# Ordering of the score-tile reuse and the transpose on VectorE in a two-layer attention kernel with hand-placed semaphores

A Trainium2 kernel in raw Bass, reviewed for correctness before it was run.

## The reference

~~~python
import numpy as np
import jax
import jax.numpy as jnp
def _softmax(x, axis=-1):
    return jax.nn.softmax(x, axis=axis)
def _gelu(x):
    return jax.nn.gelu(x, approximate=True)
def _silu(x):
    return jax.nn.silu(x)
def _sigmoid(x):
    return jax.nn.sigmoid(x)
def _layernorm(x, axis=-1, eps=1e-05):
    m = jnp.mean(x, axis=axis, keepdims=True)
    v = jnp.var(x, axis=axis, keepdims=True)
    return (x - m) / jnp.sqrt(v + eps)
def _scatter_add(tgt, idx, src, axis=0):
    return tgt.at[idx].add(src)
def _segment_sum(src, seg, n):
    return jax.ops.segment_sum(src, seg, n)
kernel_name = 'mk_adj_preln_d2_adj_r2_afdf91'
def setup_inputs(seed: int=0):
    np.random.seed(seed)
    _w = jnp.asarray
    def _rec_inputs():
        import jax
        import jax.numpy as jnp
        _gk = jax.random.key(seed)
        x = -0.0001538 + 1 * jax.random.normal(jax.random.fold_in(_gk, 1), (16, 512, 384), jnp.float32)
        _w = (1.0 + jnp.arange(512, dtype=jnp.float32)) ** (-0.5)
        _w = _w / _w.mean()
        _pij = jnp.clip(0.015625 * _w[:, None] * _w[None, :], 0.0, 1.0)
        _a = jax.random.uniform(jax.random.fold_in(_gk, 2), (16, 512, 512)) < _pij
        _af = _a.astype(jnp.float32)
        _af = _af * jax.random.uniform(jax.random.fold_in(_gk, 3), (16, 512, 512), jnp.float32, 0.05, 0.999992)
        adj = _af
        return (x, adj)
    x, adj = _rec_inputs()
    def _L0_gnn_setup():
        import jax, jax.numpy as jnp
        import numpy as np
        B, N, D, H = (8, 512, 384, 12)
        HD = D // H
        def _split_heads(x):
            b, n, _ = x.shape
            return x.reshape(b, n, H, HD).transpose(0, 2, 1, 3)
        key = jax.random.key(seed)
        ks = jax.random.split(key, 10)
        input_graph = jax.random.normal(ks[0], (B, N, D), dtype=jnp.float32)
        u = jax.random.uniform(ks[1], (B, N, N), dtype=jnp.float32)
        keep = jax.random.uniform(ks[2], (B, N, N)) < 0.15
        adj = jnp.where(keep, u, 0.0)
        s = 1.0 / np.sqrt(D)
        Wq = jax.random.normal(ks[3], (D, D), dtype=jnp.float32) * s
        bq = jnp.zeros((D,), dtype=jnp.float32)
        Wk = jax.random.normal(ks[4], (D, D), dtype=jnp.float32) * s
        bk = jnp.zeros((D,), dtype=jnp.float32)
        Wv = jax.random.normal(ks[5], (D, D), dtype=jnp.float32) * s
        bv = jnp.zeros((D,), dtype=jnp.float32)
        beta = jnp.asarray(0.1, dtype=jnp.float32)
        return {'input_graph': input_graph, 'adj': adj, 'Wq': Wq, 'bq': bq, 'Wk': Wk, 'bk': bk, 'Wv': Wv, 'bv': bv, 'beta': beta}
    _L0_gnn_all = _L0_gnn_setup()
    _L0_gnn_in = {k: v for k, v in _L0_gnn_all.items() if k in ('Wq', 'bq', 'Wk', 'bk', 'Wv', 'bv', 'beta')}
    del _L0_gnn_all
    def _L1_gnn_setup():
        import jax, jax.numpy as jnp
        import numpy as np
        NUM_HEADS = 12
        HIDDEN = 384
        HEAD = HIDDEN // NUM_HEADS
        B, N = (16, 256)
        key = jax.random.key(seed)
        ks = jax.random.split(key, 9)
        s = 0.02
        return {'x': jax.random.normal(ks[0], (B, N, HIDDEN), jnp.float32), 'spatial_encoding': jax.random.normal(ks[1], (B, N, N), jnp.float32), 'edge_encoding': jax.random.normal(ks[2], (B, N, N), jnp.float32), 'Wq': jax.random.normal(ks[3], (HIDDEN, HIDDEN), jnp.float32) * s, 'Wk': jax.random.normal(ks[4], (HIDDEN, HIDDEN), jnp.float32) * s, 'Wv': jax.random.normal(ks[5], (HIDDEN, HIDDEN), jnp.float32) * s, 'bv': jax.random.normal(ks[6], (HIDDEN,), jnp.float32) * s, 'Wo': jax.random.normal(ks[7], (HIDDEN, HIDDEN), jnp.float32) * s, 'bo': jax.random.normal(ks[8], (HIDDEN,), jnp.float32) * s}
    _L1_gnn_all = _L1_gnn_setup()
    _L1_gnn_in = {k: v for k, v in _L1_gnn_all.items() if k in ('Wq', 'Wk', 'Wv', 'bv', 'Wo', 'bo')}
    del _L1_gnn_all
    return {'x': x, 'adj': adj, 'L0_gnn_Wq': _L0_gnn_in['Wq'], 'L0_gnn_bq': _L0_gnn_in['bq'], 'L0_gnn_Wk': _L0_gnn_in['Wk'], 'L0_gnn_bk': _L0_gnn_in['bk'], 'L0_gnn_Wv': _L0_gnn_in['Wv'], 'L0_gnn_bv': _L0_gnn_in['bv'], 'L0_gnn_beta': _L0_gnn_in['beta'], 'L1_gnn_Wq': _L1_gnn_in['Wq'], 'L1_gnn_Wk': _L1_gnn_in['Wk'], 'L1_gnn_Wv': _L1_gnn_in['Wv'], 'L1_gnn_bv': _L1_gnn_in['bv'], 'L1_gnn_Wo': _L1_gnn_in['Wo'], 'L1_gnn_bo': _L1_gnn_in['bo']}
def reference(x, adj, L0_gnn_Wq, L0_gnn_bq, L0_gnn_Wk, L0_gnn_bk, L0_gnn_Wv, L0_gnn_bv, L0_gnn_beta, L1_gnn_Wq, L1_gnn_Wk, L1_gnn_Wv, L1_gnn_bv, L1_gnn_Wo, L1_gnn_bo):
    import jax
    import jax.numpy as jnp
    def _L0_gnn_ref(input_graph, adj, Wq, bq, Wk, bk, Wv, bv, beta):
        import jax, jax.numpy as jnp
        import numpy as np
        B, N, D, H = (8, 512, 384, 12)
        HD = D // H
        def _split_heads(x):
            b, n, _ = x.shape
            return x.reshape(b, n, H, HD).transpose(0, 2, 1, 3)
        q = _split_heads(input_graph @ Wq + bq)
        k = _split_heads(input_graph @ Wk + bk)
        v = _split_heads(input_graph @ Wv + bv)
        scores = jnp.einsum('bhqd,bhkd->bhqk', q, k) / jnp.sqrt(jnp.asarray(HD, input_graph.dtype))
        adj_e = adj[:, None, :, :]
        scores = scores + beta * adj_e
        scores = jnp.where(adj_e > 0, scores, jnp.asarray(-9000000000000000.0, scores.dtype))
        probs = jax.nn.softmax(scores, axis=-1)
        out = jnp.einsum('bhqk,bhkd->bhqd', probs, v)
        return out.transpose(0, 2, 1, 3).reshape(input_graph.shape[0], input_graph.shape[1], D)
    def _L1_gnn_ref(x, spatial_encoding, edge_encoding, Wq, Wk, Wv, bv, Wo, bo):
        import jax, jax.numpy as jnp
        import numpy as np
        NUM_HEADS = 12
        HIDDEN = 384
        HEAD = HIDDEN // NUM_HEADS
        B, N = (16, 256)
        b, n, h = x.shape
        scale = jnp.asarray(HIDDEN, x.dtype) ** (-0.5)
        q = (x @ Wq.T).reshape(b, n, NUM_HEADS, HEAD)
        k = (x @ Wk.T).reshape(b, n, NUM_HEADS, HEAD)
        v = (x @ Wv.T + bv).reshape(b, n, NUM_HEADS, HEAD)
        bias = (spatial_encoding + edge_encoding)[:, None]
        scores = jnp.einsum('bqhd,bkhd->bhqk', q, k) * scale + bias
        row_nonzero = jnp.any(scores != 0, axis=-1, keepdims=True)
        scores = jnp.where(row_nonzero, scores, -jnp.inf)
        p = jax.nn.softmax(scores, axis=-1)
        p = jnp.nan_to_num(p)
        out = jnp.einsum('bhqk,bkhd->bqhd', p, v).reshape(b, n, h)
        return out @ Wo.T + bo
    h = jnp.maximum(_layernorm(x, axis=-1), 0.0)
    x = x + _L0_gnn_ref(h, adj, L0_gnn_Wq, L0_gnn_bq, L0_gnn_Wk, L0_gnn_bk, L0_gnn_Wv, L0_gnn_bv, L0_gnn_beta)
    h = jnp.maximum(_layernorm(x, axis=-1), 0.0)
    x = x + _L1_gnn_ref(h, adj, adj, L1_gnn_Wq, L1_gnn_Wk, L1_gnn_Wv, L1_gnn_bv, L1_gnn_Wo, L1_gnn_bo)
    return x
_drawn_inputs = setup_inputs
def setup_inputs(seed=0):
    import zlib
    import numpy as np
    out = dict(_drawn_inputs(seed))
    spreads = {'L0_gnn_bq': (0.0, 0.698), 'L0_gnn_bk': (0.0, 2.0), 'L0_gnn_bv': (0.0, 0.1)}
    factors = {'L1_gnn_Wq': 61.904, 'L1_gnn_Wk': 62.316, 'L1_gnn_bv': 6.98, 'L1_gnn_bo': 3.32}
    for name, (base, spread) in spreads.items():
        noise = np.random.default_rng([zlib.crc32(name.encode()), seed]).standard_normal(out[name].shape)
        drawn = base * np.exp(spread * noise) if base else spread * noise
        out[name] = jnp.asarray(drawn.astype(out[name].dtype))
    for name, factor in factors.items():
        out[name] = (out[name] * factor).astype(out[name].dtype)
    return out
~~~

## The kernel before

This version failed with a data race:

~~~text
RaceCondition: Single-core race (core 0)
WRITE(s) without proper synchronization with prior op READ(s) which is DVE instruction #33, but this WRITE is only synchronized with DVE instructions through #32.
Prior Instruction I-4596 : DVE StreamTranspose wait:S[exp_done_0]>=4 out=[dt.float32@pt_set:[[16384, 128], [1, 2048]]] in=[dt.float32@s_set:[[4096, 128], [1, 2048]]]  update:S[turned_0]++1
Current Instruction I-4599 : DVE TENSOR_TENSOR_REDUCE_ADD_MIN out=[dt.float32@s_set:[[4096, 128], [1, 512]], dt.float32@nmax0_set+8:[[16, 128], [1, 1]]] in=[dt.float32@sc_set:[[2048, 128], [1, 512]], dt.float32@bias0_set+1024:[[2048, 128], [1, 512]], 300000000000000000000000000000000000000, 1] isa_opcode=174 verify=True op_name=TENSOR_TENSOR_REDUCE_ADD_MIN rd1_en=True subdim=0 shape=CustomDveShape.TTSS imm2=0.0 row=1 perf_max=0 stateful=False 
~~~

~~~python
from contextlib import ExitStack
import concourse.bass as bass
from concourse import mybir
F32 = mybir.dt.float32
F32R = mybir.dt.float32r
ACT = mybir.ActivationFunctionType
ALU = mybir.AluOpType
B, N, D, H = 16, 512, 384, 12
HD = D // H
P = 128
NT = N // P
DT = D // P
HC = P // HD
STEPS = DT
QUADS = P // HD
KB = N // HD
UNITS = HC * NT
RING = 4
PT_SLOTS = 2 * NT
COPIES = QUADS * QUADS
def chunk_ahead(c, n):
    return (c + n) // DT, (c + n) % DT
def others(c, t, layer):
    d1, a1 = chunk_ahead(c, 1)
    d0, a0 = chunk_ahead(c, -1)
    out = []
    if t == 0:
        out += [("qk", d1, 2 * a1)]
    if t == 1:
        out += [("spread", d0, a0)] if layer else []
        out += [("pv", d0, a0)]
    if t == 2:
        out += [("qk", d1, 2 * a1 + 1)]
    if t == 3 and layer:
        out += [("zero", 0, c)]
    more = {
        (0, 0): [("v", 0, 3)],
        (0, 2): [("post", -1, 0)],
        (0, 3): [("post", -1, 1), ("post", -1, 2)],
        (1, 0): [("post", -1, 3)],
        (1, 2): [("hT", 1, i) for i in range(DT)],
        (2, 2): [("v", 1, 0)],
        (2, 3): [("v", 1, 1), ("v", 1, 2)],
    }
    return out + more.get((c, t), [])
def opening():
    return [("hT", 1, i) for i in range(DT)] + [("qk", 1, 0), ("qk", 1, 1)] + [("v", 1, i) for i in range(3)]
def closing(layer):
    out = [("spread", -1, DT - 1)] if layer else []
    return out + [("pv", -1, DT - 1)] + [("post", -1, i) for i in range(NT)]
def runs(part, d):
    return not (part == "first" and d < 0 or part == "last" and d > 0)
def in_step(part, c, t, layer):
    return [x for x in others(c, t, layer) if runs(part, x[1]) and not (part == "first" and c == 0 and x[0] in ("pv", "spread"))]
def step_before(part, c, t, layer):
    if t:
        return in_step(part, c, t - 1, layer)
    if c:
        return in_step(part, c - 1, NT - 1, layer)
    if part == "first":
        return []
    return [(k, d - 1, i) for k, d, i in others(DT - 1, NT - 1, layer)]
class Ring:
    def __init__(self, layer):
        body = [x for c in range(STEPS) for t in range(NT) for x in others(c, t, layer)]
        self.slot, self.replaces = {}, {}
        held = [None] * RING
        at = 0
        for part, graph in (("opening", -1), ("first", 0), ("middle", 1), ("middle again", 2), ("last", 3), ("closing", 4)):
            items = {"opening": opening(), "closing": closing(layer)}.get(part)
            if items is None:
                items = [x for c in range(STEPS) for t in range(NT) for x in in_step(part, c, t, layer)]
            for kind, d, i in items:
                banks = range(RING) if kind == "pv" else [at % RING]
                at = 0 if kind == "pv" else at + 1
                self.slot[part, kind, d, i] = banks[0]
                self.replaces[part, kind, d, i] = [(k, g - graph, n) for k, g, n in dict.fromkeys(held[s] for s in banks if held[s])]
                for s in banks:
                    held[s] = (kind, graph + d, i)
        for (part, *item), s in list(self.slot.items()):
            if part == "middle again":
                assert self.slot["middle", *item] == s
                assert self.replaces["middle", *item] == self.replaces[part, *item]
        for part, frm in (("first", "opening"), ("middle", "middle"), ("last", "middle"), ("closing", "last")):
            for kind, d, i in others(DT - 1, NT - 1, layer):
                if (frm, kind, d, i) in self.slot:
                    self.slot.setdefault((part, kind, d - 1, i), self.slot[frm, kind, d, i])
def layer_program(nc, layer, x_in, adj, wq, wk, wv, wo, bq, bk, bv, bo, beta, x_out, mem):
    scale = float(HD) ** -0.5 if layer == 0 else float(D) ** -0.5
    masked = 2.0 ** 56
    ring = Ring(layer)
    m = mem
    per_graph = {"qk": 2 * DT, "hT": DT, "v": NT, "post": NT, "zero": DT, "spread": DT, "pv": DT}
    with ExitStack() as ctx:
        def sem(name):
            return ctx.enter_context(nc.semaphore(f"{name}_{layer}"))
        weights_in, x_loaded, adj_loaded = sem("weights_in"), sem("x_loaded"), sem("adj_loaded")
        res_loaded, x_stored, vrep_in = sem("res_loaded"), sem("x_stored"), sem("vrep_in")
        const_set, ident_cleared, small_done = sem("const_set"), sem("ident_cleared"), sem("small_done")
        scores_ready, scores_done, exp_done, turned = sem("scores_ready"), sem("scores_done"), sem("exp_done"), sem("turned")
        ready = {k: sem(f"{k}_ready") for k in per_graph}
        done = {k: sem(f"{k}_done") for k in per_graph}
        recip_dve, recip_done, keep_step, ksum_done = sem("recip_dve"), sem("recip_done"), sem("keep_step"), sem("ksum_done")
        v_added = sem("v_added")
        stats_done, mv_done, rstd_step, h_done = sem("stats_done"), sem("mv_done"), sem("rstd_step"), sem("h_done")
        hT_high, weights_high, weights_split = sem("hT_high"), sem("weights_high"), sem("weights_split")
        mask_done, bias_done, res_done, settled = sem("mask_done"), sem("bias_done"), sem("res_done"), sem("settled")
        block = ctx.enter_context(nc.Block())
        WEIGHTS = 6 if layer else 7
        def nth(kind, b, i):
            return per_graph[kind] * b + i + 1
        def settle(eng):
            eng.sem_inc(settled, 1)
        def slab(par, a, d=0):
            return (par + d + a) % 2
        def q_order(ap):
            return ap.rearrange("p (t q e) -> p q t e", q=QUADS, e=HD)
        @block.sync
        def _(sp):
            for dst, src in list(zip(m.wraw, (wq, wk, wv))) + ([(m.wo[:], wo)] if layer else []):
                sp.dma_start(dst, src.rearrange("(t p) n -> p t n", p=P)).then_inc(weights_in, 16)
            for dst, src in [(m.bvb, bv)] + ([(m.bob, bo)] if layer else []):
                sp.dma_start(dst[:], src.rearrange("(a n) -> a n", a=1).to_broadcast([P, D])).then_inc(weights_in, 16)
            if layer == 0:
                sp.dma_start(m.bq[:], bq).then_inc(weights_in, 16)
                sp.dma_start(m.bk[:], bk).then_inc(weights_in, 16)
                sp.dma_start(m.beta[:], beta.rearrange("(a n) -> a n", a=1).to_broadcast([P, 1])).then_inc(weights_in, 16)
            def load_x(b):
                sp.dma_start(m.xin[:], x_in[b].rearrange("(t p) n -> p t n", p=P)).then_inc(x_loaded, 16)
            def load_adj(b, par):
                sp.dma_start(m.bias[par][:], adj[b].rearrange("(t p) n -> p t n", p=P)).then_inc(adj_loaded, 16)
            def load_residual(b):
                sp.dma_start(m.res[:], x_in[b].rearrange("(t p) n -> p t n", p=P)).then_inc(res_loaded, 16)
            def store(b):
                if layer:
                    sp.wait_ge(done["post"], nth("post", b, NT - 1))
                else:
                    sp.wait_ge(res_done, NT * (b + 1))
                settle(sp)
                sp.dma_start(x_out[b].rearrange("(t p) n -> p t n", p=P), m.res[:]).then_inc(x_stored, 16)
            def replicate(part, b, c):
                if c == 0:
                    sp.wait_ge(v_added, NT * (b + 1))
                    settle(sp)
                if part != "first":
                    sp.wait_ge(ready["pv"], nth("pv", b - 1, c))
                settle(sp)
                for n in range(QUADS):
                    for to in range(QUADS):
                        dst = m.vrep[HD * to:HD * (to + 1), c, :, :].rearrange("p (i n) e -> p n i e", n=QUADS)[:, n]
                        sp.dma_start(dst, m.v[HD * n:HD * (n + 1), :, P * c:P * (c + 1)]).then_inc(vrep_in, 16)
            def body(part, b, par):
                if runs(part, 1):
                    sp.wait_ge(ready["hT"], nth("hT", b, DT - 1))
                    settle(sp)
                    load_x(b + 1)
                    sp.wait_ge(bias_done, NT * (b + 1))
                    settle(sp)
                    if part != "first":
                        sp.wait_ge(scores_done, UNITS * DT * b)
                    settle(sp)
                    load_adj(b + 1, 1 - par)
                for c in range(STEPS):
                    replicate(part, b, c)
                if part != "first":
                    store(b - 1)
                    sp.wait_ge(x_stored, 16 * b)
                    settle(sp)
                    load_residual(b)
            load_x(0)
            load_adj(0, 0)
            load_residual(0)
            body("first", 0, 0)
            with sp.Fori(0, (B - 2) // 2) as pair:
                body("middle", pair * 2 + 1, 1)
                body("middle", pair * 2 + 2, 0)
            body("last", B - 1, (B - 1) % 2)
            store(B - 1)
            sp.wait_ge(x_stored, 16 * B)
        @block.tensor
        def _(pe):
            halves = [(t, x, y) for t in range(DT) for x, y in ((0, 0), (0, 1), (1, 0))]
            def scores(b, d, a, t, par, opens=False):
                s = DT * (b + d) + a
                if t == 0:
                    pe.wait_ge(done["qk"], nth("qk", b + d, 2 * a + 1))
                if not opens:
                    pe.wait_ge(scores_done, UNITS * s + HC * t)
                at = slab(par, a, d)
                for j in range(HC):
                    rows = slice(HD * j, HD * (j + 1))
                    mm = nc.tensor.matmul(m.sc[:, j, :], m.q[rows, at, P * t:P * (t + 1)], m.k[rows, at, :], start=True, stop=True)
                mm.then_inc(scores_ready, 1)
            def item(part, kind, d, i, b, par):
                g = b + d
                to = m.ring[:, ring.slot[part, kind, d, i], :]
                for k0, d0, i0 in ring.replaces[part, kind, d, i]:
                    pe.wait_ge(done[k0], nth(k0, b + d0, i0))
                if kind == "hT":
                    pe.wait_ge(h_done, NT * (g + 1))
                    for t in range(NT):
                        mm = nc.tensor.transpose(to[:, P * t:P * (t + 1)], m.xin[:, t, P * i:P * (i + 1)], m.ident[:])
                if kind == "qk":
                    pe.wait_ge(done["hT"], nth("hT", g, DT - 1))
                    w, a = (m.wq, m.wk)[i % 2], i // 2
                    for n, (t, x, y) in enumerate(halves):
                        mm = nc.tensor.matmul(to, w[y][:, t, P * a:P * (a + 1)], m.hT[x][:, t, :], start=n == 0, stop=n == 3 * DT - 1)
                if kind == "v":
                    for n, (t, x, y) in enumerate(halves):
                        mm = nc.tensor.matmul(to[:, 0:D], m.hT[x][:, t, P * i:P * (i + 1)], m.wv[y][:, t, :], start=n == 0, stop=n == 3 * DT - 1)
                if kind == "zero":
                    at = slab(par, i, d)
                    pe.wait_ge(ksum_done, DT * g + i + 1)
                    for t in range(NT):
                        mm = nc.tensor.matmul(to[:, HC * t:HC * (t + 1)], m.q[:, at, P * t:P * (t + 1)], m.ksum[:, at, :], start=True, stop=True)
                if kind == "spread":
                    pe.wait_ge(recip_done, DT * g + i + 1)
                    for t in range(NT):
                        for j in range(HC):
                            mm = nc.tensor.matmul(to[HD * j:HD * (j + 1), P * t:P * (t + 1)],
                                                  m.recip[(par + d) % 2][:, t, HC * i + j:HC * i + j + 1].to_broadcast([P, HD]),
                                                  m.ident[:], start=True, stop=True)
                if kind == "pv":
                    s = DT * g + i
                    at = slab(par, i, d)
                    pe.wait_ge(vrep_in, 16 * COPIES * (s + 1))
                    pe.wait_ge(turned, NT * (s + 1))
                    settle(pe)
                    for kb in range(KB):
                        for quad in range(QUADS):
                            rows = slice(HD * quad, HD * (quad + 1))
                            for j in range(HC):
                                mm = nc.tensor.matmul(m.ring[HD * j:HD * (j + 1), quad, 0:P], m.vrep[rows, i, kb, HD * j:HD * (j + 1)],
                                                      m.pt[rows, NT * at:NT * (at + 1), N * j + HD * kb:N * j + HD * (kb + 1)],
                                                      start=kb == 0, stop=kb == KB - 1)
                if kind == "post":
                    if i == 0:
                        pe.wait_ge(done["pv"], DT * (g + 1))
                    for t in range(DT):
                        o = m.oT[:, t, P * i:P * (i + 1)]
                        if layer:
                            mm = nc.tensor.matmul(to[:, 0:D], o, m.wo[:, t, :], start=t == 0, stop=t == DT - 1)
                        else:
                            mm = nc.tensor.transpose(to[:, P * t:P * (t + 1)], o, m.ident[:])
                mm.then_inc(ready[kind], 1)
            def body(part, b, par):
                for c in range(STEPS):
                    for t in range(NT):
                        if t + 1 < NT:
                            scores(b, 0, c, t + 1, par)
                        else:
                            d1, a1 = chunk_ahead(c, 1)
                            if runs(part, d1):
                                scores(b, d1, a1, 0, par)
                        for kind, d, i in in_step(part, c, t, layer):
                            item(part, kind, d, i, b, par)
            pe.wait_ge(const_set, m.consts)
            for kind, d, i in opening():
                if kind == "qk" and i == 0:
                    pe.wait_ge(weights_in, 16 * WEIGHTS)
                    pe.wait_ge(weights_split, 3)
                item("opening", kind, d, i, -1, 1)
            scores(0, 0, 0, 0, 0, opens=True)
            body("first", 0, 0)
            with pe.Fori(0, (B - 2) // 2) as pair:
                body("middle", pair * 2 + 1, 1)
                body("middle", pair * 2 + 2, 0)
            body("last", B - 1, (B - 1) % 2)
            for kind, d, i in closing(layer):
                item("closing", kind, d, i, B, B % 2)
        @block.vector
        def _(dve):
            def scores(part, b, c, t, par):
                s = DT * b + c
                at = slab(par, c)
                if t == 0 and layer and not (part == "first" and c < 2):
                    dve.wait_ge(recip_done, s - 1)
                if c == 0 and t == 0:
                    dve.wait_ge(bias_done, NT * (b + 1))
                dve.wait_ge(scores_ready, NT * s + t + 1)
                settle(dve)
                for j in range(HC):
                    nc.vector.tensor_tensor_reduce(out=m.s[:, t % 2, N * j:N * (j + 1)], in0=m.sc[:, j, :], in1=m.bias[par][:, t, :],
                                                   scale=1.0, scalar=3.0e38, op0=ALU.add, op1=ALU.min,
                                                   accum_out=m.nmax[at][:, t, j:j + 1]).then_inc(scores_done, 1)
            def turn(part, b, c, t, par):
                s = DT * b + c
                dve.wait_ge(exp_done, UNITS * s + HC * (t + 1))
                if t == 0 and not (part == "first" and c < 2):
                    dve.wait_ge(ready["pv"], s - 1)
                nc.vector.transpose(out=m.pt[:, NT * slab(par, c) + t, :], in_=m.s[:, t % 2, :]).then_inc(turned, 1)
            def recip(b, c, par):
                s = DT * b + c
                nc.vector.reciprocal(m.recip[par][:, :, HC * c:HC * (c + 1)], m.sums[slab(par, c)][:]).then_inc(recip_dve, 1)
            def item(part, kind, d, i, b, par):
                g = b + d
                frm = m.ring[:, ring.slot[part, kind, d, i], :]
                if kind == "hT":
                    dve.wait_ge(hT_high, nth("hT", g, i))
                    nc.vector.scalar_tensor_tensor(out=m.hT[1][:, i, :], in0=frm, scalar=0.0, in1=m.hT[0][:, i, :].bitcast(F32),
                                                   op0=ALU.add, op1=ALU.subtract).then_inc(done["hT"], 1)
                if kind == "zero":
                    dve.wait_ge(ready["zero"], nth("zero", g, i))
                    nc.vector.tensor_tensor(m.rowsum[slab(par, i, d)][:], frm[:, 0:UNITS].rearrange("p (t j) -> p t j", t=NT),
                                            m.biassum[(par + d) % 2][:].to_broadcast([P, NT, HC]), ALU.add).then_inc(done["zero"], 1)
                if kind == "pv" and layer:
                    dve.wait_ge(ready["pv"], nth("pv", g, i))
                    dve.wait_ge(done["spread"], nth("spread", g, i))
                    nc.vector.tensor_tensor(q_order(m.oT[:, i, :]), m.ring[:, :, 0:P].rearrange("p q (t e) -> p q t e", e=HD),
                                            q_order(m.rspread[:]), ALU.mult).then_inc(done["pv"], 1)
                if kind == "post":
                    dve.wait_ge(ready["post"], nth("post", g, i))
                    if layer:
                        if i == 0:
                            dve.wait_ge(res_done, g + 1)
                        nc.vector.tensor_tensor(m.res[:, i, :], frm[:, 0:D], m.res[:, i, :], ALU.add).then_inc(done["post"], 1)
                    else:
                        if i >= 2:
                            dve.wait_ge(res_done, NT * g + i - 1)
                        nc.vector.tensor_tensor(m.onorm[:, i % 2, :].rearrange("p (h e) -> p h e", h=H),
                                                frm[:, 0:D].rearrange("p (h e) -> p h e", h=H),
                                                m.recip[(par + d) % 2][:, i, :].rearrange("p (h o) -> p h o", o=1).to_broadcast([P, H, HD]),
                                                ALU.mult).then_inc(done["post"], 1)
            def stats(g, opens, tiles):
                if tiles[0] == 0:
                    dve.wait_ge(x_loaded, 16 * (g + 1))
                for t in tiles:
                    nc.vector.bn_stats(m.stats[:, t, :], m.xin[:, t, :]).then_inc(stats_done, 1)
            def aggregate(g, opens):
                if not opens:
                    dve.wait_ge(h_done, NT * g)
                dve.wait_ge(stats_done, NT * (g + 1))
                settle(dve)
                for t in range(NT):
                    nc.vector.bn_aggr(m.mv[:, t, :], m.stats[:, t, :]).then_inc(mv_done, 1)
            def body(part, b, par):
                for c in range(STEPS):
                    d0, a0 = chunk_ahead(c, -1)
                    for t in range(NT):
                        scores(part, b, c, t, par)
                        for kind, d, i in step_before(part, c, t, layer):
                            item(part, kind, d, i, b, par)
                        if t:
                            turn(part, b, c, t - 1, par)
                        elif not (part == "first" and c == 0):
                            turn("first" if part == "first" else "middle", b + d0, a0, NT - 1, (par + d0) % 2)
                            recip(b + d0, a0, (par + d0) % 2)
                        if runs(part, 1):
                            if (c, t) == (0, 2):
                                stats(b + 1, False, (0, 1))
                            if (c, t) == (0, 3):
                                stats(b + 1, False, (2, 3))
                            if (c, t) == (1, 0):
                                aggregate(b + 1, False)
            dve.wait_ge(const_set, m.consts)
            stats(0, True, range(NT))
            aggregate(0, True)
            if layer == 0:
                dve.wait_ge(weights_in, 16 * WEIGHTS)
                nc.vector.tensor_scalar(m.nbeta[:], m.beta[:], -1.0, None, ALU.mult).then_inc(small_done, 1)
                nc.vector.tensor_scalar(m.bqs[:], m.bq[:], -scale, None, ALU.mult).then_inc(small_done, 1)
            for n, w in enumerate((m.wq, m.wk, m.wv)):
                dve.wait_ge(weights_high, n + 1)
                nc.vector.scalar_tensor_tensor(out=w[1][:], in0=m.wraw[n], scalar=0.0, in1=w[0][:].bitcast(F32),
                                               op0=ALU.add, op1=ALU.subtract).then_inc(weights_split, 1)
            for i in range(DT):
                item("opening", "hT", 1, i, -1, 1)
            body("first", 0, 0)
            with dve.Fori(0, (B - 2) // 2) as pair:
                body("middle", pair * 2 + 1, 1)
                body("middle", pair * 2 + 2, 0)
            body("last", B - 1, (B - 1) % 2)
            if layer:
                item("closing", "zero", -1, DT - 1, B, B % 2)
            turn("middle", B - 1, DT - 1, NT - 1, (B - 1) % 2)
            recip(B - 1, DT - 1, (B - 1) % 2)
            for kind, d, i in closing(layer):
                item("closing", kind, d, i, B, B % 2)
        @block.scalar
        def _(act):
            def exp(part, b, c, t, j, par):
                s = DT * b + c
                at = slab(par, c)
                if t == 0 and j == 0 and not (part == "first" and c < 2):
                    act.wait_ge(recip_dve, s - 1)
                act.wait_ge(scores_done, UNITS * s + HC * t + j + 1)
                tile = m.s[:, t % 2, N * j:N * (j + 1)]
                nc.scalar.activation(tile, tile, ACT.Exp, bias=m.nmax[at][:, t, j:j + 1], scale=-1.0,
                                     accum_out=m.sums[at][:, t, j:j + 1]).then_inc(exp_done, 1)
            def relu(g, tiles):
                if tiles[0] == 0:
                    act.wait_ge(rstd_step, 4 * (g + 1))
                for t in tiles:
                    nc.scalar.activation(m.xin[:, t, :], m.xin[:, t, :], ACT.Relu, bias=m.nmr[:, t:t + 1],
                                         scale=m.rstd[:, t:t + 1]).then_inc(h_done, 1)
            def bias(g, par, i):
                if i == 0:
                    act.wait_ge(adj_loaded, 16 * (g + 1))
                tile = m.bias[par][:, i, :]
                nc.scalar.activation(tile, tile, ACT.Copy, scale=-2.0, accum_out=m.biassum[par][:, i, :]).then_inc(bias_done, 1)
            def item(part, kind, d, i, b, par):
                g = b + d
                frm = m.ring[:, ring.slot[part, kind, d, i], :]
                if kind == "hT":
                    act.wait_ge(ready["hT"], nth("hT", g, i))
                    nc.scalar.activation(m.hT[0][:, i, :], frm, ACT.Copy).then_inc(hT_high, 1)
                if kind == "qk":
                    act.wait_ge(ready["qk"], nth("qk", g, i))
                    a = i // 2
                    to = (m.q, m.k)[i % 2][:, slab(par, a, d), :]
                    if layer == 0 and i % 2 == 0:
                        nc.scalar.activation(to, frm, ACT.Identity, bias=m.bqs[:, a:a + 1], scale=-scale).then_inc(done["qk"], 1)
                    elif layer == 0:
                        nc.scalar.activation(to, frm, ACT.Identity, bias=m.bk[:, a:a + 1]).then_inc(done["qk"], 1)
                    elif i % 2 == 0:
                        nc.scalar.activation(to, frm, ACT.Copy, scale=-scale).then_inc(done["qk"], 1)
                    else:
                        if not (part == "opening" and a == 0):
                            act.wait_ge(ksum_done, DT * g + a)
                        nc.scalar.activation(to, frm, ACT.Copy, accum_out=m.ksum1[:]).then_inc(done["qk"], 1)
                if kind == "v":
                    act.wait_ge(ready["v"], nth("v", g, i))
                    if part != "opening" and i == 0:
                        act.wait_ge(vrep_in, 16 * COPIES * DT * g)
                    nc.scalar.activation(m.v[:, i, :], frm[:, 0:D], ACT.Copy).then_inc(done["v"], 1)
                if kind == "spread":
                    act.wait_ge(ready["spread"], nth("spread", g, i))
                    if not (part == "first" and d == 0 and i == 0):
                        act.wait_ge(done["pv"], DT * g + i)
                    nc.scalar.activation(m.rspread[:], frm, ACT.Copy).then_inc(done["spread"], 1)
                if kind == "pv" and layer == 0:
                    act.wait_ge(ready["pv"], nth("pv", g, i))
                    nc.scalar.activation(q_order(m.oT[:, i, :]), m.ring[:, :, 0:P].rearrange("p q (t e) -> p q t e", e=HD),
                                         ACT.Copy).then_inc(done["pv"], 1)
            def first_ones(items):
                return [x for x in items[:1] if x[0] != "pv"]
            def body(part, b, par):
                for c in range(STEPS):
                    for t in range(NT):
                        exp(part, b, c, t, 0, par)
                        exp(part, b, c, t, 1, par)
                        before = step_before(part, c, t, layer)
                        for kind, d, i in before:
                            if (kind, d, i) not in first_ones(before):
                                item(part, kind, d, i, b, par)
                        exp(part, b, c, t, 2, par)
                        exp(part, b, c, t, 3, par)
                        if runs(part, 1):
                            if layer and (c, t) in ((0, 1), (0, 2), (0, 3), (1, 0)):
                                bias(b + 1, 1 - par, NT * c + t - 1)
                            if (c, t) == (1, 1):
                                relu(b + 1, (0, 1))
                            if (c, t) == (1, 2):
                                relu(b + 1, (2, 3))
                        for kind, d, i in first_ones(in_step(part, c, t, layer)):
                            item(part, kind, d, i, b, par)
            act.wait_ge(weights_in, 16 * WEIGHTS)
            for n, w in enumerate((m.wq, m.wk, m.wv)):
                nc.scalar.activation(w[0][:], m.wraw[n], ACT.Copy).then_inc(weights_high, 1)
            relu(0, range(NT))
            for i in range(DT):
                item("opening", "hT", 1, i, -1, 1)
            if layer:
                for i in range(NT):
                    bias(0, 0, i)
            else:
                act.wait_ge(small_done, 2)
            for kind, d, i in opening():
                if kind != "hT":
                    item("opening", kind, d, i, -1, 1)
            body("first", 0, 0)
            with act.Fori(0, (B - 2) // 2) as pair:
                body("middle", pair * 2 + 1, 1)
                body("middle", pair * 2 + 2, 0)
            body("last", B - 1, (B - 1) % 2)
            for kind, d, i in closing(layer):
                item("closing", kind, d, i, B, B % 2)
        @block.gpsimd
        def _(pool):
            def rstd(g, opens):
                n = 4 * g
                pool.wait_ge(mv_done, NT * (g + 1))
                if not opens:
                    pool.wait_ge(h_done, NT * g)
                nc.gpsimd.tensor_tensor(m.veps[:], m.mv[:, :, 1], m.eps[:], ALU.add).then_inc(rstd_step, 1)
                pool.wait_ge(rstd_step, n + 1)
                nc.gpsimd.tensor_tensor(m.rstd[:], m.veps[:], m.neghalf[:], ALU.pow).then_inc(rstd_step, 1)
                pool.wait_ge(rstd_step, n + 2)
                nc.gpsimd.tensor_tensor(m.meanr[:], m.mv[:, :, 0], m.rstd[:], ALU.mult).then_inc(rstd_step, 1)
                pool.wait_ge(rstd_step, n + 3)
                nc.gpsimd.tensor_tensor(m.nmr[:], m.meanr[:], m.negone[:], ALU.mult).then_inc(rstd_step, 1)
            def bias(g, par, i, opens=False):
                n = NT * g + i
                tile = m.bias[par][:, i, :]
                if i == 0:
                    pool.wait_ge(adj_loaded, 16 * (g + 1))
                if not (opens and i == 0):
                    pool.wait_ge(bias_done, n)
                settle(pool)
                nc.gpsimd.tensor_scalar(m.mask[:], tile, 0.0, masked, ALU.is_le, ALU.mult).then_inc(mask_done, 1)
                pool.wait_ge(mask_done, 2 * n + 1)
                nc.gpsimd.tensor_tensor(tile, tile, m.nbeta[:].to_broadcast([P, N]), ALU.mult).then_inc(mask_done, 1)
                pool.wait_ge(mask_done, 2 * n + 2)
                nc.gpsimd.tensor_tensor(tile, tile, m.mask[:], ALU.add).then_inc(bias_done, 1)
            def add_bv(g, i):
                pool.wait_ge(done["v"], nth("v", g, i))
                nc.gpsimd.tensor_tensor(m.v[:, i, :], m.v[:, i, :], m.bvb[:], ALU.add).then_inc(v_added, 1)
            def add_residual(g, i):
                if i == 0:
                    pool.wait_ge(res_loaded, 16 * (g + 1))
                pool.wait_ge(done["post"], nth("post", g, i))
                nc.gpsimd.tensor_tensor(m.res[:, i, :], m.res[:, i, :], m.onorm[:, i % 2, :], ALU.add).then_inc(res_done, 1)
            def add_bo(b):
                pool.wait_ge(res_loaded, 16 * (b + 1))
                nc.gpsimd.tensor_tensor(m.res[:], m.res[:], m.bob[:].rearrange("p (a n) -> p a n", a=1).to_broadcast([P, NT, D]),
                                        ALU.add).then_inc(res_done, 1)
            def sum_k(g, a, at):
                pool.wait_ge(done["qk"], nth("qk", g, 2 * a + 1))
                settle(pool)
                nc.gpsimd.tensor_scalar(m.ksum[:, at, :], m.headmask[:], m.ksum1[:], None, ALU.mult).then_inc(ksum_done, 1)
            def keep(b, c, par):
                s = DT * b + c
                at = slab(par, c)
                pool.wait_ge(done["zero"], s + 1)
                settle(pool)
                nc.gpsimd.tensor_scalar(m.mz[:], m.nmax[at][:], 0.0, None, ALU.is_equal).then_inc(keep_step, 1)
                nc.gpsimd.tensor_scalar(m.rz[:], m.rowsum[at][:], 0.0, None, ALU.is_equal).then_inc(keep_step, 1)
                pool.wait_ge(keep_step, 4 * s + 2)
                nc.gpsimd.tensor_tensor(m.mz[:], m.mz[:], m.rz[:], ALU.mult).then_inc(keep_step, 1)
                pool.wait_ge(keep_step, 4 * s + 3)
                settle(pool)
                nc.gpsimd.tensor_scalar(m.mz[:], m.mz[:], -1.0, 1.0, ALU.mult, ALU.add).then_inc(keep_step, 1)
                pool.wait_ge(keep_step, 4 * s + 4)
                pool.wait_ge(recip_dve, s + 1)
                r = m.recip[par][:, :, HC * c:HC * (c + 1)]
                nc.gpsimd.tensor_tensor(r, r, m.mz[:], ALU.mult).then_inc(recip_done, 1)
            def body(part, b, par):
                for c in range(STEPS):
                    d0, a0 = chunk_ahead(c, -1)
                    d1, a1 = chunk_ahead(c, 1)
                    for t in range(NT):
                        if layer and t == 0 and not (part == "first" and c == 0):
                            keep(b + d0, a0, (par + d0) % 2)
                        if layer and t == 3 and runs(part, d1):
                            sum_k(b + d1, a1, slab(par, a1, d1))
                        if (c, t) == (0, 0):
                            add_bv(b, 1)
                            add_bv(b, 2)
                        if (c, t) == (0, 1):
                            add_bv(b, 3)
                        if (c, t) == (2, 3) and runs(part, 1):
                            add_bv(b + 1, 0)
                        if runs(part, 1):
                            if (c, t) == (1, 1):
                                rstd(b + 1, False)
                            if layer == 0 and (c, t) in ((0, 2), (1, 1), (1, 2), (1, 3)):
                                bias(b + 1, 1 - par, {(0, 2): 0, (1, 1): 1, (1, 2): 2, (1, 3): 3}[c, t])
                        if layer == 0 and part != "first":
                            if (c, t) == (0, 3):
                                add_residual(b - 1, 0)
                            if (c, t) == (1, 0):
                                add_residual(b - 1, 1)
                                add_residual(b - 1, 2)
                            if (c, t) == (1, 1):
                                add_residual(b - 1, 3)
                        if layer and (c, t) == (2, 2):
                            add_bo(b)
            nc.gpsimd.memset(m.neghalf[:], -0.5).then_inc(const_set, 1)
            nc.gpsimd.memset(m.negone[:], -1.0).then_inc(const_set, 1)
            nc.gpsimd.memset(m.eps[:], 1e-5).then_inc(const_set, 1)
            nc.gpsimd.memset(m.ident[:], 0.0).then_inc(ident_cleared, 1)
            nc.gpsimd.memset(m.headmask[:], 1.0).then_inc(ident_cleared, 1)
            pool.wait_ge(ident_cleared, 2)
            nc.gpsimd.affine_select(out=m.ident[:], in_=m.ident[:], compare_op=ALU.not_equal, fill=1.0, base=0,
                                    pattern=[[-1, P]], channel_multiplier=1).then_inc(const_set, 1)
            nc.gpsimd.affine_select(out=m.headmask[:], in_=m.headmask[:], compare_op=ALU.is_ge, fill=0.0, base=0,
                                    pattern=[[-HD, HC]], channel_multiplier=1).then_inc(ident_cleared, 1)
            pool.wait_ge(ident_cleared, 3)
            nc.gpsimd.affine_select(out=m.headmask[:], in_=m.headmask[:], compare_op=ALU.is_ge, fill=0.0, base=HD - 1,
                                    pattern=[[HD, HC]], channel_multiplier=-1).then_inc(const_set, 1)
            pool.wait_ge(const_set, m.consts)
            pool.wait_ge(weights_in, 16 * WEIGHTS)
            rstd(0, True)
            if layer == 0:
                pool.wait_ge(small_done, 2)
                for i in range(NT):
                    bias(0, 0, i, opens=True)
            else:
                sum_k(0, 0, 0)
            add_bv(0, 0)
            body("first", 0, 0)
            with pool.Fori(0, (B - 2) // 2) as pair:
                body("middle", pair * 2 + 1, 1)
                body("middle", pair * 2 + 2, 0)
            body("last", B - 1, (B - 1) % 2)
            if layer:
                keep(B - 1, DT - 1, (B - 1) % 2)
            else:
                for i in range(NT):
                    add_residual(B - 1, i)
class Memory:
    def __init__(self, nc, ctx):
        def sb(name, shape, dt=F32):
            return ctx.enter_context(nc.sbuf_tensor(name, shape, dt))
        def ps(name, shape):
            return ctx.enter_context(nc.psum_tensor(name, shape, F32))
        self.consts = 5
        self.wq, self.wk, self.wv = ([sb(f"{n}{i}", [P, DT, D], F32R) for i in range(2)] for n in ("wq", "wk", "wv"))
        self.wo = sb("wo", [P, DT, D])
        self.bq, self.bqs, self.bk = sb("bq", [P, DT]), sb("bqs", [P, DT]), sb("bk", [P, DT])
        self.bvb, self.bob = sb("bvb", [P, D]), sb("bob", [P, D])
        self.beta, self.nbeta = sb("beta", [P, 1]), sb("nbeta", [P, 1])
        self.ident, self.headmask = sb("ident", [P, P]), sb("headmask", [P, HC])
        self.neghalf, self.negone, self.eps = (sb(n, [P, NT]) for n in ("neghalf", "negone", "eps"))
        self.xin, self.res = sb("xin", [P, NT, D]), sb("res", [P, NT, D])
        self.stats, self.mv = sb("stats", [P, NT, 6]), sb("mv", [P, NT, 2])
        self.veps, self.rstd, self.meanr, self.nmr = (sb(n, [P, NT]) for n in ("veps", "rstd", "meanr", "nmr"))
        self.hT = [sb(f"hT{i}", [P, DT, N], F32R) for i in range(2)]
        self.q, self.k = sb("q", [P, 2, N]), sb("k", [P, 2, N])
        self.v = sb("v", [P, NT, D])
        self.vrep = sb("vrep", [P, DT, KB, P])
        self.bias = [sb(f"bias{i}", [P, NT, N]) for i in range(2)]
        self.biassum = [sb(f"biassum{i}", [P, NT, 1]) for i in range(2)]
        self.mask = sb("mask", [P, N])
        self.rspread = self.mask
        self.s = sb("s", [P, 2, HC * N])
        self.pt = sb("pt", [P, PT_SLOTS, HC * N])
        self.wraw = [self.pt[:, i, 0:DT * D].rearrange("p (t n) -> p t n", t=DT) for i in range(3)]
        self.nmax = [sb(f"nmax{i}", [P, NT, HC]) for i in range(2)]
        self.rowsum = [sb(f"rowsum{i}", [P, NT, HC]) for i in range(2)]
        self.sums = [sb(f"sums{i}", [P, NT, HC]) for i in range(2)]
        self.mz, self.rz = sb("mz", [P, NT, HC]), sb("rz", [P, NT, HC])
        self.recip = [sb(f"recip{i}", [P, NT, H]) for i in range(2)]
        self.ksum1, self.ksum = sb("ksum1", [P, 1]), sb("ksum", [P, 2, HC])
        self.oT = sb("oT", [P, DT, N])
        self.onorm = self.wo[:, 0:2, :]
        self.sc = ps("sc", [P, HC, N])
        self.ring = ps("ring", [P, RING, N])
def two_attention_layers(nc: bass.Bass, x, adj, wq0, bq0, wk0, bk0, wv0, bv0, beta0, wq1, wk1, wv1, bv1, wo1, bo1, out):
    x1 = nc.dram_tensor("x_between", [B, N, D], F32, kind="Internal").ap()
    with ExitStack() as ctx:
        mem = Memory(nc, ctx)
        layer_program(nc, 0, x, adj, wq0, wk0, wv0, None, bq0, bk0, bv0, None, beta0, x1, mem)
        layer_program(nc, 1, x1, adj, wq1, wk1, wv1, wo1, None, None, bv1, bo1, None, out, mem)
def kernel(x, adj, L0_gnn_Wq, L0_gnn_bq, L0_gnn_Wk, L0_gnn_bk, L0_gnn_Wv, L0_gnn_bv, L0_gnn_beta,
           L1_gnn_Wq, L1_gnn_Wk, L1_gnn_Wv, L1_gnn_bv, L1_gnn_Wo, L1_gnn_bo):
    import numpy as _np
    import concourse.bacc as _bacc
    from concourse import mybir as _mybir
    from concourse.bass_utils import run_bass_kernel_spmd as _run
    def columns(a):
        return _np.asarray(a).reshape(-1, 128).T
    ins = {
        "x": x, "adj": adj,
        "wq0": L0_gnn_Wq, "bq0": columns(L0_gnn_bq), "wk0": L0_gnn_Wk, "bk0": columns(L0_gnn_bk),
        "wv0": L0_gnn_Wv, "bv0": L0_gnn_bv, "beta0": _np.asarray(L0_gnn_beta).reshape(1),
        "wq1": _np.asarray(L1_gnn_Wq).T, "wk1": _np.asarray(L1_gnn_Wk).T, "wv1": _np.asarray(L1_gnn_Wv).T,
        "bv1": L1_gnn_bv, "wo1": _np.asarray(L1_gnn_Wo).T, "bo1": L1_gnn_bo,
    }
    nc = _bacc.Bacc("TRN2", target_bir_lowering=False, num_devices=1)
    arrays, args = {}, []
    for name, a in ins.items():
        a = _np.ascontiguousarray(a)
        arrays[f"in_{name}"] = a
        args.append(nc.dram_tensor(f"in_{name}", a.shape, _mybir.dt.from_np(a.dtype), kind="ExternalInput").ap())
    out = nc.dram_tensor("out_x", (16, 512, 384), _mybir.dt.float32, kind="ExternalOutput").ap()
    two_attention_layers(nc, *args, out)
    r = _run(nc, [arrays], core_ids=[0])
    return r.results[0]["out_x"]
~~~

## The change

The score tile `m.s` has two slots. The block transpose of a slot must finish before the scores two tiles later overwrite it. The change makes `scores` wait on `turned` for that transpose. It also moves each transpose, and the reciprocal that follows the last one of a chunk, ahead of the step's other VectorE work, so the slot is released early and the new wait rarely stalls.

~~~diff
--- before.py
+++ after.py
@@ -276,8 +276,10 @@
                 if t == 0 and layer and not (part == "first" and c < 2):
                     dve.wait_ge(recip_done, s - 1)
                 if c == 0 and t == 0:
                     dve.wait_ge(bias_done, NT * (b + 1))
+                if not (part == "first" and c == 0 and t < 2):
+                    dve.wait_ge(turned, NT * s + t - 1)
                 dve.wait_ge(scores_ready, NT * s + t + 1)
                 settle(dve)
                 for j in range(HC):
                     nc.vector.tensor_tensor_reduce(out=m.s[:, t % 2, N * j:N * (j + 1)], in0=m.sc[:, j, :], in1=m.bias[par][:, t, :],
@@ -337,15 +339,15 @@
                 for c in range(STEPS):
                     d0, a0 = chunk_ahead(c, -1)
                     for t in range(NT):
                         scores(part, b, c, t, par)
-                        for kind, d, i in step_before(part, c, t, layer):
-                            item(part, kind, d, i, b, par)
                         if t:
                             turn(part, b, c, t - 1, par)
                         elif not (part == "first" and c == 0):
                             turn("first" if part == "first" else "middle", b + d0, a0, NT - 1, (par + d0) % 2)
                             recip(b + d0, a0, (par + d0) % 2)
+                        for kind, d, i in step_before(part, c, t, layer):
+                            item(part, kind, d, i, b, par)
                         if runs(part, 1):
                             if (c, t) == (0, 2):
                                 stats(b + 1, False, (0, 1))
                             if (c, t) == (0, 3):
~~~

## The check

The check is the build for the chip, then a run in the instruction-level simulator with its race detector on. The run must end, and the outputs must be finite and agree with the reference within bounds. The ways it can end:

A. it passes
B. a data race: two accesses to the same memory (SBUF, PSUM or DRAM) that nothing orders, a PSUM bank conflict among them
C. a semaphore race: a wait that different increments can meet, or an increment or clear that is not ordered with a wait and can change what the wait sees
D. deadlock or hang: instructions wait on each other for ever, whether the build finds the cycle, the simulator stops, or the run times out
E. NaN or inf turns up in an output or on the way
F. wrong values: finite, but they differ from the reference by more than the check allows
G. a read of memory that was never written or still holds another tile's data, or an access out of bounds
H. the build refuses the kernel: no space, an operand or instruction that the hardware rules do not allow, or a check of the builder such as low-precision accumulation
I. the chip stops the program with an error

## The review, before the run

Write u = NT*s + t for the running tile number.

**The repaired hazard.** `scores(u)` writes slot t%2, last read by `turn(u-2)`, which is increment u-1 of `turned`. The wait `dve.wait_ge(turned, NT * s + t - 1)` is exactly that. VectorE issues `turn(u-2)` in step u-1, so the wait can be met. The skip covers only u = 0 and 1. `turned` rises by 4 per chunk through first, middle and last, so the looped values agree.

**Deadlock from the move.** `turn(u-1)` waits `exp_done` >= HC*u. ScalarE reaches those exps after its items of `in_step(u-2)`. VectorE has already served that list in step u-1. The t == 0 wait `ready["pv"]` >= s-1 names a product that PE issues one chunk earlier. No cycle found.

**Same-engine order.** The earlier report shows that VectorE program order does not count: the write was synchronized only through the instruction just before the transpose. The Trainium skill's VectorE page also says the pipeline drain does not make a same-engine read-after-write safe. In steady state, the chain `scores_done`, exp, `exp_done` covers everything up to the previous step's scores.
- `stats`/`mv`: explicit waits. Safe.
- `hT`: through `hT_high`. Safe.
- `nmax`, `sums`: through `exp_done`, `recip_dve` and, in layer 1, `recip_done`. Safe.
- `pt`: `turned` one way, `ready["pv"]` the other. Safe.

**The end of layer 0 lacks that chain.** After the last tile VectorE runs `turn`, then `recip(B - 1, DT - 1, ...)`, then the closing posts.
- `post(15, 0)` reads all twelve heads of `m.recip[1][:, 0, :]`, including the four just written.
- Its only wait is `ready["post"]`. That leads back through `done["pv"]` and `ready["pv"]` to PE's wait on `turned`.
- `turned` comes from the transpose just before `recip`, so the reciprocal itself is not covered.
- In layer 0 only exp waits on `recip_dve`, and no exp is left.
- For earlier graphs, three more score tiles lie between `recip` and the first post.

**`onorm` at the same place.** GpSimd reads it in `add_residual`; VectorE guards the rewrite only under `if i >= 2`.
- Slots 0 and 1 of a new graph need the previous graph's tiles 2 and 3 to have been read.
- In the middle graphs `bias_done` at (0,0) supplies this, because `bias(b+1, 3)` follows `add_residual(b-1, 3)` on GpSimd.
- The last graph prepares no next bias. `post(15, 0)` needs `res_done` >= 59 and `post(15, 1)` needs 60. VectorE's last such wait, in `post(14, 3)`, was 58.
- SP's vrep copies precede its `store` wait on `res_done`, so they carry no later GpSimd order to PE.

Both closing gaps are unordered accesses, whatever the timing. The earlier run stopped at the third score tile, so it never tested them.

**Shared DMA semaphore.** Several chunks of `vrep_in` copies can be in flight together: 48 copies in the first graph, while PE waits for 256. The Trainium skill's DMA page warns about this pattern. It matters only if the detector does not take one queue as ordered.

**Other buffers.**
- `sc`: PE waits on `scores_done`. Safe.
- `ring`: every replaced item's `done` is waited on. Safe.
- `q`/`k` slabs: PE issues the next qk after the old reads. Safe.
- `m.v`: ScalarE waits for all of the previous graph's copies. Safe.
- `bias`: loads wait on `bias_done` and `scores_done`. Safe.
- PSUM: row tiles in `scores` and `pv` write different banks. Safe.

**Layout and numerics.** The 32×32 transposes, `vrep` with kb = 4i + n, and `q_order` agree on key and query numbering. Negated scores with a running min give exp(score − max). A fully masked row becomes uniform, as in the reference. The change adds no new operand form.

Least trust: the layer 0 closing posts on VectorE, against both `recip` and `onorm`.

Chances: A 15%, B 68%, C 6%, D 4%, E 1%, F 3%, G 1%, H 1%, I 1%.

Forecast: B

## The result

The version failed with a semaphore race.

~~~text
SemaphoreRace: PE (I-557) waits for semaphore $105 vrep_in_0 >= 256, which can be met by SP (I-72) (incremented it to 16), SP (I-73) (incremented it to 32), SP (I-74) (incremented it to 48), SP (I-75) (incremented it to 64), SP (I-76) (incremented it to 80), SP (I-77) (incremented it to 96), SP (I-78) (incremented it to 112), SP (I-79) (incremented it to 128), SP (I-80) (incremented it to 144), SP (I-81) (incremented it to 160), SP (I-82) (incremented it to 176), SP (I-83) (incremented it to 192), SP (I-84) (incremented it to 208), SP (I-85) (incremented it to 224), SP (I-86) (incremented it to 240), SP (I-87) (incremented it to 256) and also by SP (I-91) (incremented it to 304), SP (I-92) (incremented it to 320), SP (I-93) (incremented it to 336), SP (I-94) (incremented it to 352), SP (I-95) (incremented it to 368), SP (I-96) (incremented it to 384), SP (I-97) (incremented it to 400), SP (I-98) (incremented it to 416), SP (I-99) (incremented it to 432), SP (I-100) (incremented it to 448), SP (I-101) (incremented it to 464), SP (I-102) (incremented it to 480), SP (I-103) (incremented it to 496), SP (I-104) (incremented it to 512), SP (I-106) (incremented it to 528), SP (I-107) (incremented it to 544): on hardware the wait may pass after either.
~~~

## The repair

A later version passed the same check. Against the failing version:

~~~diff
--- before.py
+++ after.py
@@ -74,7 +74,8 @@
                 banks = range(RING) if kind == "pv" else [at % RING]
                 at = 0 if kind == "pv" else at + 1
                 self.slot[part, kind, d, i] = banks[0]
-                self.replaces[part, kind, d, i] = [(k, g - graph, n) for k, g, n in dict.fromkeys(held[s] for s in banks if held[s])]
+                self.replaces[part, kind, d, i] = [
+                    (k, g - graph, n) for k, (g, n) in sorted({h[0]: h[1:] for h in sorted(held[s] for s in banks if held[s])}.items())]
                 for s in banks:
                     held[s] = (kind, graph + d, i)
         for (part, *item), s in list(self.slot.items()):
@@ -95,7 +96,7 @@
         def sem(name):
             return ctx.enter_context(nc.semaphore(f"{name}_{layer}"))
         weights_in, x_loaded, adj_loaded = sem("weights_in"), sem("x_loaded"), sem("adj_loaded")
-        res_loaded, x_stored, vrep_in = sem("res_loaded"), sem("x_stored"), sem("vrep_in")
+        res_loaded, x_stored, vrep_in = sem("res_loaded"), sem("x_stored"), [sem(f"vrep_in_{c}") for c in range(DT)]
         const_set, ident_cleared, small_done = sem("const_set"), sem("ident_cleared"), sem("small_done")
         scores_ready, scores_done, exp_done, turned = sem("scores_ready"), sem("scores_done"), sem("exp_done"), sem("turned")
         ready = {k: sem(f"{k}_ready") for k in per_graph}
@@ -135,7 +136,7 @@
                 if layer:
                     sp.wait_ge(done["post"], nth("post", b, NT - 1))
                 else:
-                    sp.wait_ge(res_done, NT * (b + 1))
+                    sp.wait_ge(res_done, NT * (b + 1) + 2)
                 settle(sp)
                 sp.dma_start(x_out[b].rearrange("(t p) n -> p t n", p=P), m.res[:]).then_inc(x_stored, 16)
             def replicate(part, b, c):
@@ -148,7 +149,7 @@
                 for n in range(QUADS):
                     for to in range(QUADS):
                         dst = m.vrep[HD * to:HD * (to + 1), c, :, :].rearrange("p (i n) e -> p n i e", n=QUADS)[:, n]
-                        sp.dma_start(dst, m.v[HD * n:HD * (n + 1), :, P * c:P * (c + 1)]).then_inc(vrep_in, 16)
+                        sp.dma_start(dst, m.v[HD * n:HD * (n + 1), :, P * c:P * (c + 1)]).then_inc(vrep_in[c], 16)
             def body(part, b, par):
                 if runs(part, 1):
                     sp.wait_ge(ready["hT"], nth("hT", b, DT - 1))
@@ -223,7 +224,7 @@
                 if kind == "pv":
                     s = DT * g + i
                     at = slab(par, i, d)
-                    pe.wait_ge(vrep_in, 16 * COPIES * (s + 1))
+                    pe.wait_ge(vrep_in[i], 16 * COPIES * (g + 1))
                     pe.wait_ge(turned, NT * (s + 1))
                     settle(pe)
                     for kb in range(KB):
@@ -317,8 +318,9 @@
                             dve.wait_ge(res_done, g + 1)
                         nc.vector.tensor_tensor(m.res[:, i, :], frm[:, 0:D], m.res[:, i, :], ALU.add).then_inc(done["post"], 1)
                     else:
-                        if i >= 2:
-                            dve.wait_ge(res_done, NT * g + i - 1)
+                        if i == 0:
+                            dve.wait_ge(recip_dve, DT * (g + 1))
+                        dve.wait_ge(res_done, NT * g + i + 1)
                         nc.vector.tensor_tensor(m.onorm[:, i % 2, :].rearrange("p (h e) -> p h e", h=H),
                                                 frm[:, 0:D].rearrange("p (h e) -> p h e", h=H),
                                                 m.recip[(par + d) % 2][:, i, :].rearrange("p (h o) -> p h o", o=1).to_broadcast([P, H, HD]),
@@ -423,7 +425,8 @@
                 if kind == "v":
                     act.wait_ge(ready["v"], nth("v", g, i))
                     if part != "opening" and i == 0:
-                        act.wait_ge(vrep_in, 16 * COPIES * DT * g)
+                        for copied in vrep_in:
+                            act.wait_ge(copied, 16 * COPIES * g)
                     nc.scalar.activation(m.v[:, i, :], frm[:, 0:D], ACT.Copy).then_inc(done["v"], 1)
                 if kind == "spread":
                     act.wait_ge(ready["spread"], nth("spread", g, i))
@@ -567,6 +570,8 @@
                                 add_residual(b - 1, 3)
                         if layer and (c, t) == (2, 2):
                             add_bo(b)
+            if layer == 0:
+                nc.gpsimd.memset(m.onorm[:], 0.0).then_inc(res_done, 2)
             nc.gpsimd.memset(m.neghalf[:], -0.5).then_inc(const_set, 1)
             nc.gpsimd.memset(m.negone[:], -1.0).then_inc(const_set, 1)
             nc.gpsimd.memset(m.eps[:], 1e-5).then_inc(const_set, 1)
~~~

## Which parts matter

Each of these was run through the same check:

- only the part of the repair at lines 77 to 77 (from `self.replaces[part, kind, d, i] = [(k, g - graph, n) for k, g, n in di`) of the failing version: failed with a semaphore race, as before
- only the part of the repair at lines 320 to 321 (from `if i >= 2:`) of the failing version: failed with a semaphore race, as before
- the repair without its part at lines 77 to 77 (from `self.replaces[part, kind, d, i] = [(k, g - graph, n) for k, g, n in di`) of the failing version: passed the check
- the repair without its part at lines 320 to 321 (from `if i >= 2:`) of the failing version: failed with a data race ("RaceCondition: Single-core race (core 0) / WRITE(wo) without proper synchronization with prior op READ(wo) which is Pool instruction #58, but this WRITE is only synchronized with Pool instructions through #50. / Prior Instruction I-6329 :  PL TensorTensor wait:S[post_done_0]>=R[Pool_tmp_6326] out=[dt.float32@res_set:[[1536, 128], [1, 384]]] in=[dt.float32@res_set:[[1536, 128], [1, 384]], dt.float32@wo_set:[[1152, 128], [1, 384]]] op=AluOpType.add  update:S[res_done_0]++1")

## Why

**The fault.** All copies into `m.vrep` raise one semaphore: `.then_inc(vrep_in, 16)`. PE waits with `pe.wait_ge(vrep_in, 16 * COPIES * (s + 1))`, and COPIES is 4*4 = 16. For s = 0, the first `pv` item of the layer, the wait is for 256, which is meant to say that the 16 copies of chunk 0 have landed.

In `replicate`, the wait on `v_added` applies only under `if c == 0`. The wait on `ready["pv"]` applies only under `if part != "first"`. So in the first graph nothing but `settle(sp)` stands between the copies of chunks 0, 1 and 2. That line raises another semaphore and waits for no copy. All 48 copies, 768 counts, may be in flight while PE waits for 256.

The message follows from this. SP I-72 to I-87 are chunk 0, counting from 16 to 256. I-91 raises the count to 304, and (304 - 256) / 16 = 3, so it is the third copy of chunk 1. I-104, at 512, is the last of chunk 1. I-106 and I-107, at 528 and 544, are the first two of chunk 2. If chunk 1 or 2 copies finish while one of chunk 0 is still moving, the sum can reach 256 too early. Why the message omits chunk 1's first two copies and the rest of chunk 2 is not settled.

The fault is not in the changed lines. The version before had the same `vrep_in` code, but its run stopped on the score tile. This run reports that race no more.

**The cure.** The repair makes `vrep_in` a list with one semaphore per chunk. Each copy raises `vrep_in[c]`, and PE does `pe.wait_ge(vrep_in[i], 16 * COPIES * (g + 1))`. The next batch on the same semaphore belongs to the next graph. SP issues it only after `ready["pv"]` for this chunk, which PE raises after the wait. At that wait, only this batch can supply the missing 256 counts, so all 16 copies must have landed. This cures the fault. ScalarE's wait before rewriting `m.v` now goes over all three semaphores. No run isolates the `vrep_in` lines, but no other lines of the repair touch that semaphore.

**The other parts.** The change to `self.replaces` has nothing to do with it: alone it fails as before, and the repair without it passes. The part at `if i >= 2:` alone also leaves the semaphore race.

Without that part the repair fails with a data race on `wo`, which holds `m.onorm`. That run needs care, because it keeps the new memset, which raises `res_done` by 2. The old wait `NT * g + i - 1` is then two adds too weak. For g = 0, i = 2 it asks for 1, which the memset alone supplies. The printed Pool instruction works at offset 0 of both `res` and `wo`, so it is the add of tile 0 that this wait should have covered. The new wait, the memset and the `+ 2` in `store` therefore go together.

**Not settled.** That run does not show whether the failing version, with only `vrep_in` split, would have raced on `onorm` or on `recip` at the end of layer 0. The repair adds waits at both places: `dve.wait_ge(recip_dve, DT * (g + 1))`, and a `res_done` wait for tiles 0 and 1. The version with only the `vrep_in` lines was not run.

## On a chip

Yes, depending on timing: PE could start the `pv` matmuls on `m.vrep` bytes that have not yet landed and give wrong attention output without an error. This rests on the Trainium skill's DMA page (05-dma-engines.md), which says completion is not in order per issuing engine and reports, on trn2, stale data read when two DMAs in flight shared one semaphore. No chip run of this kernel is shown.

## The review in hindsight

The review found the place and the numbers: "48 copies in the first graph, while PE waits for 256." It then set the matter aside with "It matters only if the detector does not take one queue as ordered", gave C 6%, and forecast B.

The review gave no ground for trusting that the detector takes one queue as ordered. The skill page it named says in plain terms that one queue's completions are not in order, so nothing closed the suspicion. `replicate` has no wait between chunks in the first graph, and all chunks raise one semaphore; with completions out of order, that made the threshold of 256 ambiguous.

The order of events also pointed to C. The first `pv` wait comes in the second chunk of the first graph, while the two closing gaps lie after the last graph of layer 0. The review noted that the earlier run stopped at the third score tile, but used this only for the closing gaps. It holds for `vrep_in` as well.

The two closing gaps got new waits in the repair. "Both closing gaps are unordered accesses, whatever the timing" remains unproved, since no run shown tests them in the failing version's own counts.

## What to carry to other kernels

For every semaphore raised by DMAs, count how many batches can be in flight when a threshold is waited for. If a later batch can be issued before the earlier wait has passed and while the earlier batch may still be in flight, a threshold short of the total does not say which batch landed, even on one queue; giving each batch in flight its own semaphore cures it. After a repaired race, read the code beyond the point where the last run stopped, since that run says nothing about it. When a new increment is added to a semaphore, recheck every wait on it: a threshold that the increment can now help to meet becomes too weak unless it is shifted too.
